# A change to a kernel

A Trainium2 kernel in raw Bass. Each change is traced through the code before it is run; then its result is given, and at the end why.

## The inputs

From the reference program:

~~~python
kernel_name = 'mk_seq_preln_d2_jaxref_r8_110f9f'
~~~

The reference program's inputs, by name, type and shape:

~~~text
L0_attn_hidden_states: float32 [2, 512, 512]
L0_attn_wq: float32 [4096, 512]
L0_attn_wk: float32 [1024, 512]
L0_attn_wv: float32 [1024, 512]
L0_attn_wo: float32 [512, 4096]
L0_ffn_gate_t: int32 [1792, 512]
L0_ffn_up_t: int32 [1792, 512]
L0_ffn_down_t: int32 [512, 1792]
L0_ffn_gate_s: float32 [1792]
L0_ffn_up_s: float32 [1792]
L0_ffn_down_s: float32 [512]
L1_attn_w_qkv: float32 [1536, 512]
L1_attn_b_qkv: float32 [1536]
L1_attn_w_out: float32 [512, 512]
L1_attn_b_out: float32 [512]
L1_ffn_A: float32 [64, 16, 512]
L1_ffn_B: float32 [64, 512, 16]
L1_ffn_Wr: float32 [64, 512]
~~~

## The kernel

This version passes the check below. Parts that the changes do not touch are left out, as marked.

~~~python
from contextlib import ExitStack
import numpy as np
import concourse.bass as bass
from concourse import mybir
P = 128
F32 = mybir.dt.float32
F32R = mybir.dt.float32r
I32 = mybir.dt.int32
ALU = mybir.AluOpType
ACT = mybir.ActivationFunctionType
BATCH, SEQ, D = 2, 512, 512
TOK = BATCH * SEQ
NT = TOK // P
DC = D // P
QT = SEQ // P
HEADS0, KV0, HD0 = 32, 8, 128
PER_KV = HEADS0 // KV0
# ... lines 18 to 22 left out
EPS = 1e-5
# ... lines 24 to 27 left out
class Model:
    def __init__(self, dram, x, ident, xT_hi, xT_lo, ident_in, ln_loaded, ln_semaphores, stats, moments):
        self.dram, self.x, self.ident = dram, x, ident
        self.xT_hi, self.xT_lo = xT_hi, xT_lo
        self.ident_in, self.ln_loaded, self.ln_semaphores = ident_in, ln_loaded, ln_semaphores
        self.stats, self.moments = stats, moments
def wait(engine, semaphore, value):
    if isinstance(value, int) and value <= 0:
        return
    engine.wait_ge(semaphore, value)
# ... lines 38 to 41 left out
LN_SEMAPHORES = ("stats_done", "moments_done", "var_done", "root_done", "inverse_done", "normal_done",
                 "turned_done", "hi_done", "lo_done")
def take_moments(nc, dve, m, number, t):
    stats_done, moments_done = m.ln_semaphores[:2]
    nc.vector.bn_stats(m.stats[:, t, :], m.x[:, t, :]).then_inc(stats_done, 1)
    dve.wait_ge(stats_done, number * NT + t + 1)
    nc.vector.bn_aggr(m.moments[:, t, :], m.stats[:, t, :]).then_inc(moments_done, 1)
class LayerNorm:
    def __init__(self, nc, m, ctx, number, normal, turned, load=None):
        self.nc, self.m, self.load, self.normal, self.turned = nc, m, load, normal, turned
        self.before, self.tiles_before = number, number * NT
# ... lines 53 to 116 stand in the diff
ROTATIONS = [x for x in PROJECTIONS if x[1] != "values"]
OUTPUTS = [x for s in range(GROUP) for x in
           ([(s, "out", 0), (s, "out", 1)] if SIDE[s] == "out" else []) + [(s, "attend", 0)]]
def attention0_phase(nc, m):
    dram = m.dram
    with ExitStack() as ctx:
        def sb(what, shape, dt=F32):
            return ctx.enter_context(nc.sbuf_tensor(f"a0_{what}", shape, dt))
        def pair(what, shape):
            return sb(f"{what}_hi", shape, F32R), sb(f"{what}_lo", shape, F32R)
        def sem(what):
            return ctx.enter_context(nc.semaphore(f"a0_{what}"))
        raw = sb("raw", [P, SLOTS, 512])
        zeros = sb("zeros", [P, 512])
        wq = pair("wq", [P, PER_KV, DC, HD0])
        wk = pair("wk", [P, DC, HD0])
        wv = pair("wv", [P, DC, HD0])
        wo = pair("wo", [P, PER_KV, D])
        keys = pair("keys", [P, BATCH, SEQ])
        values_turned = sb("values_turned", [P, SEQ])
        values = pair("values", [P, BATCH, QT, HD0])
        query = pair("query", [P, 4, SEQ])
# ... lines 139 to 146 left out
        total = sb("total", [P, 2, QT])
        inverse = sb("inverse", [P, 2, QT])
        probsT = pair("probsT", [P, 2, SEQ])
        attended = pair("attended", [P, BATCH, PER_KV, SEQ])
        ps_proj = ctx.enter_context(nc.psum_tensor("a0_ps_proj", [P, 2, 512], F32))
# ... lines 152 to 157 left out
        query_made, keys_made, values_made = sem("query_made"), sem("keys_made"), sem("values_made")
        rotation_scaled, rotation_added = sem("rotation_scaled"), sem("rotation_added")
        rotation_hi, rotation_split = sem("rotation_hi"), sem("rotation_split")
        values_copied, values_placed = sem("values_copied"), sem("values_placed")
        values_hi, values_split = sem("values_hi"), sem("values_split")
        score_made, first_scaled, score_masked = sem("score_made"), sem("first_scaled"), sem("score_masked")
        exp_done, total_inverted, probs_ready = sem("exp_done"), sem("total_inverted"), sem("probs_ready")
        turned, turned_hi, turned_split = sem("turned"), sem("turned_hi"), sem("turned_split")
        attend_made, attended_hi, attended_split = sem("attend_made"), sem("attended_hi"), sem("attended_split")
# ... lines 167 to 175 left out
        def values_count(g, s):
            return 2 * g + (2 if s == 1 else 3)
# ... lines 178 to 196 left out
        def projection_bank(g, s, what):
            return PROJECTIONS.index((s, what)) % 2
        def wait_projection_bank(pe, g, s, what):
            at = PROJECTIONS.index((s, what)) - 2
            gb = g if at >= 0 else g - 1
            sb_, before = PROJECTIONS[at]
# ... lines 203 to 206 left out
            else:
                wait(pe, rotation_scaled, rotation(gb, sb_, before))
        def wait_output_bank(pe, g, s, what, half):
            at = OUTPUTS.index((s, what, half)) - 2
            gb = g
            while True:
                if at < 0:
                    at, gb = at + len(OUTPUTS), gb - 1
                sb_, before, hb = OUTPUTS[at]
                if isinstance(gb, int) and gb < 0:
                    return
                if present(gb, sb_, before):
                    break
                at -= 2
            if before == "out":
                wait(pe, out_added, out_count(gb, sb_, hb))
            else:
                wait(pe, attended_split, GROUP * gb + sb_ + 1)
        norm = LayerNorm(nc, m, ctx, 0, [probs[:, k // 2, k % 2 * D:(k % 2 + 1) * D] for k in range(4)],
                         [ps[:, k, :] for ps in (ps_turn, ps_score) for k in range(2)], load=dram["x"])
# ... lines 227 to 239 stand in the diff
                wait(sp, piece_split, c - SLOTS + 1)
                fetch(c, what, which, 0)
            def group(g, last):
                for c, (what, which, _) in enumerate(PIECES):
                    if last and what != "wo":
                        continue
                    number = len(FIRST_PIECES) + c
                    done = len([x for x in PIECES[:c] if x[0] == "wo"]) if last else c
                    if last:
                        wait(sp, piece_split, len(FIRST_PIECES) + len(PIECES) * g + done)
                    else:
                        wait(sp, piece_split, len(PIECES) * g + number - SLOTS + 1)
# ... lines 252 to 256 left out
        def _(pool):
# ... lines 258 to 260 left out
            def split(number, count, landed, what, which):
                slot = number % SLOTS
                hi, lo = targets[what]
                if what in ("wq", "wo"):
                    hi, lo = hi[:, which], lo[:, which]
                if what == "wo":
                    src = raw[:, slot, :]
                else:
                    src = raw[:, slot, :].rearrange("p (c n) -> p c n", c=DC)
                    if what in ("wk", "wv"):
                        hi, lo = hi[:], lo[:]
                pool.wait_ge(raw_in[slot], 16 * landed)
                zero = zeros[:] if what == "wo" else zeros[:].rearrange("p (c n) -> p c n", c=DC)
                nc.gpsimd.tensor_tensor(hi, src, zero, ALU.add).then_inc(piece_hi, 1)
                pool.wait_ge(piece_hi, count + 1)
                nc.gpsimd.tensor_tensor(lo, src, hi.bitcast(F32), ALU.subtract).then_inc(piece_split, 1)
# ... lines 277 to 306 left out
            def group(g, last):
                for s in range(GROUP):
# ... lines 309 to 312 left out
                    for c, (what, which, step) in enumerate(PIECES):
# ... lines 314 to 317 left out
                        before = (2 if slot == 0 else 1) + len([x for x in range(c) if (len(FIRST_PIECES) + x) % SLOTS == slot])
                        if last:
                            done = len([x for x in PIECES[:c] if x[0] == "wo"])
                            before = (2 if slot == 0 else 1) + len(
# ... lines 322 to 325 left out
                        split(number, len(FIRST_PIECES) + len(PIECES) * g + done, 2 * g + before + 1, what, which)
                    if SIDE[s] == "keys" and present(g, s, "keys"):
                        split_rotated(g, s, "keys")
                    if present(g, s, "query"):
                        add_rotation(rotation(g, s, "query"))
            group(0, False)
            with pool.Fori(1, KV0 - 1) as g:
                group(g, False)
# ... lines 334 to 340 stand in the diff
                u = (s + 3) % GROUP
                b, j = u // PER_KV, u % PER_KV
                bank = projection_bank(g, s, "query")
                gq = g if s + 3 < GROUP else g + 1
                if chunks[0] == 0:
                    wait_projection_bank(pe, g, s, "query")
                    wait(pe, piece_split, weights_ready("wq", j, gq))
                for c in chunks:
                    last = product(nc, ps_proj[:, bank, :], (wq[0][:, j, c, :], wq[1][:, j, c, :]),
                                   (xT(m.xT_hi, c, b * SEQ, SEQ), xT(m.xT_lo, c, b * SEQ, SEQ)), c == 0, c == DC - 1)
                if chunks[-1] == DC - 1:
                    last.then_inc(query_made, 1)
# ... lines 353 to 360 left out
            def make_keys(g, s):
                b = 1 if s < 4 else 0
                bank = projection_bank(g, s, "keys")
                wait_projection_bank(pe, g, s, "keys")
                wait(pe, piece_split, weights_ready("wk", 0, g if b else g + 1))
                for c in range(DC):
                    last = product(nc, ps_proj[:, bank, :], (wk[0][:, c, :], wk[1][:, c, :]),
                                   (xT(m.xT_hi, c, b * SEQ, SEQ), xT(m.xT_lo, c, b * SEQ, SEQ)), c == 0, c == DC - 1)
                last.then_inc(keys_made, 1)
            def make_values(g, s):
                b = 1 if s < 4 else 0
                bank = projection_bank(g, s, "values")
                wait_projection_bank(pe, g, s, "values")
                wait(pe, piece_split, weights_ready("wv", 0, g if b else g + 1))
                for c in range(DC):
                    last = product(nc, ps_proj[:, bank, :], (wv[0][:, c, :], wv[1][:, c, :]),
                                   (xT(m.xT_hi, c, b * SEQ, SEQ), xT(m.xT_lo, c, b * SEQ, SEQ)), c == 0, c == DC - 1)
                last.then_inc(values_made, 1)
            def place_values(g, s):
                wait(pe, values_copied, values_count(g, s))
                for t in range(QT):
                    last = nc.tensor.transpose(ps_proj[:, projection_bank(g, s, "values"), t * P:(t + 1) * P],
                                               values_turned[:, t * P:(t + 1) * P], m.ident[:])
                last.then_inc(values_placed, 1)
            def score(g, s, i):
                u = (s + 1) % GROUP
                gu = g if s + 1 < GROUP else g + 1
                n = GROUP * gu + u
                b = u // PER_KV
                if i == 0:
                    wait(pe, rotation_split, query_rotation(gu, u))
                    if u == 0:
                        wait(pe, rotation_split, rotation(gu - 1, 4, "keys"))
                    elif u == PER_KV:
                        wait(pe, rotation_split, rotation(gu, 0, "keys"))
                wait(pe, score_masked, 4 * n + i - 1)
                q = (query[0][:, u % 4, i * P:(i + 1) * P], query[1][:, u % 4, i * P:(i + 1) * P])
                k = (keys[0][:, b, 0:P * (i + 1)], keys[1][:, b, 0:P * (i + 1)])
                product(nc, ps_score[:, i % 2, 0:P * (i + 1)], q, k, True, True).then_inc(score_made, 1)
# ... lines 400 to 434 left out
            def step(g, s):
# ... lines 436 to 455 left out
                if SIDE[s] == "values" and present(g, s, "values"):
                    place_values(g, s)
# ... lines 458 to 461 left out
                    turn(n, s, 3)
                if present(g, s, "query"):
                    make_query(g, s, [2, 3])
# ... lines 465 to 472 stand in the diff
                for s in range(GROUP):
                    step(g, s)
            for s in range(GROUP):
                step(KV0 - 1, s)
            for s in range(4):
                step(KV0, s)
# ... lines 479 to 485 stand in the diff
                slot = (s + 1) % 2
                at, w = SCORE_AT[i], P * (i + 1)
                dve.wait_ge(score_made, 4 * n + i + 1)
                if i > 0:
                    dve.sem_inc(wait_passed, 1)
                src = ps_score[:, i % 2, 0:w]
                if i == 0:
                    wait(dve, turned, 4 * (n - 1))
                    nc.vector.tensor_tensor(first_tile[:], src, unscale[:], ALU.mult).then_inc(first_scaled, 1)
                    dve.wait_ge(first_scaled, n + 1)
                    dve.sem_inc(wait_passed, 1)
                    src = first_tile[:]
                nc.vector.tensor_tensor_reduce(
                    out=probs[:, slot, at:at + w], in0=src, in1=causal[:, SEQ - w:SEQ], scale=-float(HD0) ** -0.5,
                    scalar=-LOWEST, op0=ALU.add, op1=ALU.min, accum_out=least[:, slot, i:i + 1]).then_inc(score_masked, 1)
            def split_turned(g, s, t):
# ... lines 502 to 504 left out
                nc.vector.tensor_tensor(probsT[1][:, t % 2, 0:w], ps_turn[:, t % 2, 0:w],
                                        probsT[0][:, t % 2, 0:w].bitcast(F32), ALU.subtract).then_inc(turned_split, 1)
            def rotate(g, s, what):
                bank = projection_bank(g, s, what)
                src = ps_proj[:, bank, :]
                cos, sin = (cos_q, sin_q) if what == "query" else (cos_k, sin_k)
                if what == "query":
                    dve.wait_ge(query_made, GROUP * g + s + 4)
                else:
                    dve.wait_ge(keys_made, 2 * g + (2 if s == 0 else 3))
                wait(dve, rotation_added, rotation(g, s, what) - 1)
# ... lines 516 to 521 stand in the diff
                    mask(g, s, 0)
                    mask(g, s, 1)
                if present(g, s, "attend"):
# ... lines 525 to 528 left out
                if side == "out":
                    b = 1 if s < 4 else 0
                    for h in range(2):
                        t = b * QT + 2 * (s % 2) + h
                        count = out_count(g, s, h)
                        dve.wait_ge(out_made, count)
                        wait(dve, out_added, count - QT)
                        nc.vector.tensor_tensor(m.x[:, t, :], ps_out[:, OUTPUTS.index((s, "out", h)) % 2, :],
                                                m.x[:, t, :], ALU.add).then_inc(out_added, 1)
                        if last_steps:
                            dve.wait_ge(out_added, count)
                            take_moments(nc, dve, m, 1, t)
                elif last_steps and s == 0:
                    dve.wait_ge(out_added, out_count(KV0 - 1, 7, 1))
                    for t in range(QT):
                        take_moments(nc, dve, m, 1, t)
                if present(g, s, "score"):
                    mask(g, s, 2)
                    mask(g, s, 3)
                if side == "keys":
                    rotate(g, s, "keys")
# ... lines 550 to 564 stand in the diff
                    b, j = s // PER_KV, s % PER_KV
# ... lines 566 to 573 stand in the diff
                for s in range(GROUP):
                    step(g, s)
            for s in range(GROUP):
                step(KV0 - 1, s)
            for s in range(4):
# ... lines 579 to 585 stand in the diff
                tile = probs[:, slot, SCORE_AT[i]:SCORE_AT[i + 1]]
                act.wait_ge(score_masked, 4 * n + i + 1)
                nc.scalar.activation(tile, tile, ACT.Exp, bias=least[:, slot, i:i + 1], scale=-1.0,
                                     accum_out=total[:, slot, i:i + 1]).then_inc(exp_done, 1)
            def round_turned(g, s, t):
                n = GROUP * g + s
                w = SEQ - t * P
                act.wait_ge(turned, 4 * n + t + 1)
                wait(act, attend_made, 4 * n + t - 1)
                nc.scalar.copy(probsT[0][:, t % 2, 0:w], ps_turn[:, t % 2, 0:w]).then_inc(turned_hi, 1)
            def round_rotated(g, s, what):
                act.wait_ge(rotation_added, rotation(g, s, what))
                if what == "query":
                    hi = query[0][:, (s + 3) % 4, :]
                    wait(act, score_made, 4 * (GROUP * g + s + 3 - 4) + 4)
                else:
                    b = 1 if s < 4 else 0
                    hi = keys[0][:, b, :]
                    wait(act, score_made, 4 * GROUP * g if b else 4 * (GROUP * g + PER_KV))
                nc.scalar.copy(hi, rotated[:]).then_inc(rotation_hi, 1)
            def step(g, s):
                n = GROUP * g + s
                if present(g, s, "score"):
                    exponent(g, s, 0)
                    exponent(g, s, 1)
                if present(g, s, "attend"):
                    round_turned(g, s, 0)
                    round_turned(g, s, 1)
                side = SIDE[s] if present(g, s, SIDE[s]) else None
                if side == "values":
                    act.wait_ge(values_made, values_count(g, s))
                    nc.scalar.copy(values_turned[:], ps_proj[:, projection_bank(g, s, "values"), :]).then_inc(values_copied, 1)
                if present(*step_before(g, s), "query"):
                    round_rotated(*step_before(g, s), "query")
                if present(g, s, "score"):
                    exponent(g, s, 2)
                    exponent(g, s, 3)
                if present(g, s, "attend"):
                    round_turned(g, s, 2)
                    round_turned(g, s, 3)
                if side == "values":
                    b = 1 if s < 4 else 0
                    act.wait_ge(values_placed, values_count(g, s))
                    wait(act, attend_made, 4 * GROUP * g if b else 4 * (GROUP * g + PER_KV))
                    nc.scalar.copy(values[0][:, b], ps_proj[:, projection_bank(g, s, "values"), :].rearrange(
                        "p (t d) -> p t d", t=QT)).then_inc(values_hi, 1)
                if side == "keys":
                    round_rotated(g, s, "keys")
                if present(g, s, "score"):
                    slot = (s + 1) % 2
                    act.wait_ge(total_inverted, n + 2)
                    for i in range(QT):
                        tile = probs[:, slot, SCORE_AT[i]:SCORE_AT[i + 1]]
                        nc.scalar.activation(tile, tile, ACT.Copy, scale=inverse[:, slot, i:i + 1]).then_inc(probs_ready, 1)
                if present(g, s, "attend"):
                    b, j = s // PER_KV, s % PER_KV
                    act.wait_ge(attend_made, 4 * n + 4)
# ... lines 643 to 649 stand in the diff
            with act.Fori(1, KV0 - 1) as g:
                for s in range(GROUP):
                    step(g, s)
            for s in range(GROUP):
                step(KV0 - 1, s)
def ffn0_phase(nc, m):
    dram = m.dram
    with ExitStack() as ctx:
        def sb(what, shape, dt=F32):
            return ctx.enter_context(nc.sbuf_tensor(f"f0_{what}", shape, dt))
        def pair(what, shape):
            return sb(f"{what}_hi", shape, F32R), sb(f"{what}_lo", shape, F32R)
        def sem(what):
            return ctx.enter_context(nc.semaphore(f"f0_{what}"))
# ... lines 664 to 684 left out
        norm = LayerNorm(nc, m, ctx, 1, [x[:, k, :] for x in (hidden, silu) for k in range(2)],
# ... lines 686 to 688 left out
        def _(sp):
# ... lines 690 to 692 left out
            def fetch(f, k):
                wait(sp, weights_split, 3 * f - 3)
                for w, name in enumerate(("gate", "up", "down")):
                    sp.dma_start(raw[:, k, w, :], dram[name][f]).then_inc(raw_in[k][w], 16)
# ... lines 697 to 701 left out
        def split_hi(act, f, k, use):
            for w, hi in enumerate((gate[0][:, k], up[0][:, k], down[0][:, f, :])):
# ... lines 704 to 709 left out
                nc.scalar.copy(hi, src).then_inc(weights_hi, 1)
        def split_lo(dve, f, k):
            for w, (hi, lo) in enumerate(((gate[0][:, k], gate[1][:, k]), (up[0][:, k], up[1][:, k]),
                                          (down[0][:, f, :], down[1][:, f, :]))):
                src = raw[:, k, w, :]
                if w < 2:
                    src = src.rearrange("p (c n) -> p c n", c=DC)
                dve.wait_ge(weights_hi, 3 * f + w + 1)
# ... lines 718 to 724 stand in the diff
                    split_hi(act, f + 1, 1 - k, use + k)
                for b in range(BATCH):
                    q = 2 * f + b
# ... lines 728 to 738 left out
                    nc.scalar.copy(hi, hidden[:, b, :]).then_inc(hidden_hi, 1)
# ... lines 740 to 747 left out
        def _(dve):
# ... lines 749 to 787 left out
        def _(pe):
# ... lines 789 to 799 left out
            def add_to_sums(f, k, first=False, last=False):
                pe.wait_ge(hidden_split, 2 * f + 1)
                for t in range(QT):
                    at = slice(t * P, (t + 1) * P)
                    mm = product(nc, ps_out[:, t, :], (hidden0[0][:, k, at], hidden0[1][:, k, at]),
                                 (down[0][:, f, :], down[1][:, f, :]), first, last)
                    if last:
# ... lines 807 to 813 stand in the diff
            add_to_sums(0, 0, first=True)
            make(1, 1, 1)
            with pe.Fori(1, FC // 2) as i:
# ... lines 817 to 829 left out
HPC = P // HD1
# ... lines 831 to 838 left out
def attention1_phase(nc, m):
    dram = m.dram
    with ExitStack() as ctx:
        def sb(what, shape, dt=F32):
            return ctx.enter_context(nc.sbuf_tensor(f"a1_{what}", shape, dt))
        def pair(what, shape):
            return sb(f"{what}_hi", shape, F32R), sb(f"{what}_lo", shape, F32R)
        def sem(what):
            return ctx.enter_context(nc.semaphore(f"a1_{what}"))
        raw = sb("raw", [P, 4, 512])
        zeros = sb("zeros", [P, 512])
        wq, wk, wv = pair("wq", [P, DC, P]), pair("wk", [P, DC, P]), pair("wv", [P, DC, P])
# ... lines 851 to 855 left out
        query, keys = pair("query", [P, SEQ]), pair("keys", [P, SEQ])
        stacked_q = sb("stacked_q", [P, BATCH, PAIRS, 2, SEQ], F32R)
        stacked_k = sb("stacked_k", [P, BATCH, PAIRS, SEQ], F32R)
        values_turned = sb("values_turned", [P, SEQ])
        values = sb("values", [P, BATCH, QT, HPC, 2, HD1], F32R)
# ... lines 861 to 863 left out
        total = sb("total", [P, 2, QT, 4])
        inverse = sb("inverse", [P, QT, 4])
# ... lines 866 to 875 left out
        raw_in = [sem(f"{w}_in") for w in ("wq", "wk", "wv", "wo")]
# ... lines 877 to 882 left out
        operand_hi, operand_split, values_hi = sem("operand_hi"), sem("operand_split"), sem("values_hi")
        score_made, score_masked, exp_done = sem("score_made"), sem("score_masked"), sem("exp_done")
        turned, turned_hi, turned_split, attend_made = sem("turned"), sem("turned_hi"), sem("turned_split"), sem("attend_made")
        total_inverted, attend_summed, result_made = sem("total_inverted"), sem("attend_summed"), sem("result_made")
# ... lines 887 to 939 left out
        norm = LayerNorm(nc, m, ctx, 2, [probs[:, k, 0:D] for k in range(4)],
# ... lines 941 to 943 left out
        def _(sp):
# ... lines 945 to 961 left out
            def load(c, what, of):
# ... lines 963 to 983 left out
        def _(pool):
# ... lines 985 to 1005 left out
            def split(landed, count, what):
                w = ("wq", "wk", "wv", "wo").index(what)
                pair_ = (wq, wk, wv, wo)[w]
                src, zero = raw[:, w, :], zeros[:]
                if what != "wo":
                    src, zero = (x.rearrange("p (c n) -> p c n", c=DC) for x in (src, zero))
                pool.wait_ge(raw_in[w], 16 * landed)
                nc.gpsimd.tensor_tensor(pair_[0][:], src, zero, ALU.add).then_inc(piece_hi, 1)
                pool.wait_ge(piece_hi, count)
                nc.gpsimd.tensor_tensor(pair_[1][:], src, pair_[0][:].bitcast(F32), ALU.subtract).then_inc(piece_split, 1)
# ... lines 1016 to 1037 left out
            pool.wait_ge(m.ln_semaphores[LN_SEMAPHORES.index("normal_done")], 3 * NT)
# ... lines 1039 to 1045 left out
        def _(pe):
# ... lines 1047 to 1068 left out
            def score(cu, u, i):
                n, b, j = STEPS1 * cu + u, u // HPC, u % HPC
                if i == 0 and j == 0:
                    wait(pe, stacked_q_in, 16 * DMAS_Q * (2 * cu + b + 1))
                    wait(pe, stacked_k_in, 16 * DMAS_K * (2 * cu + b + 1))
                wait(pe, score_masked, 4 * n + i - 1)
                nc.tensor.matmul(ps_score[:, i % 2, 0:P * (i + 1)], stacked_q[:, b, j // 2, j % 2, i * P:(i + 1) * P],
                                 stacked_k[:, b, j // 2, 0:P * (i + 1)], start=True, stop=True).then_inc(score_made, 1)
# ... lines 1077 to 1087 left out
            def attend(cu, u, part):
# ... lines 1089 to 1099 left out
                if part == 1:
                    last.then_inc(attend_made, 1)
            def turn_gathered(cu, u):
# ... lines 1103 to 1108 left out
                for t in range(QT):
                    last = nc.tensor.transpose(ps_back[:, t], gathered[:, t * P:(t + 1) * P], m.ident[:])
                last.then_inc(gathered_turned, 1)
            def turn_result(p):
                wait(pe, result_made, 2 * p + 2)
# ... lines 1114 to 1120 stand in the diff
                if turning:
                    turn(*turning, 0)
                    turn(*turning, 1)
                if scoring:
                    score(*scoring, 0)
                    score(*scoring, 1)
                if turning:
                    turn(*turning, 2)
                if attending:
                    attend(*attending, 0)
                if scoring:
                    score(*scoring, 2)
                    score(*scoring, 3)
                if attending:
                    attend(*attending, 1)
                if s % 4 == 0 and unit(*earlier(c, s, 1)[:2], 0):
                    turn_gathered(*earlier(c, s, 1)[:2])
                if result_period(c, s) is not None:
                    turn_result(result_period(c, s))
                if side(c, s):
                    side_work(c, s)
            each_chunk(pe, step)
        @block.vector
        def _(dve):
            norm.vector(dve)
            dve.wait_ge(consts_in, 16 * 3)
            def add_bias(c, s):
                what = side(c, s)
                of = c + 1 if what == "query" or s >= 8 else c
                add = bias[:, 0 if what == "query" else 1, bass.ds(of, 1)]
# ... lines 1151 to 1160 left out
            def mask(cu, u, i):
                n = STEPS1 * cu + u
                at, w = SCORE_AT[i], P * (i + 1)
                if i == 0:
                    wait(dve, turned, 3 * (n - 3))
                dve.wait_ge(score_made, 4 * n + i + 1)
                dve.sem_inc(wait_passed, 1)
                nc.vector.tensor_tensor_reduce(
                    out=probs[:, u % 4, at:at + w], in0=ps_score[:, i % 2, 0:w], in1=causal[:, SEQ - w:SEQ],
                    scale=-float(HD1) ** -0.5, scalar=-LOWEST, op0=ALU.add, op1=ALU.min,
                    accum_out=least[:, u % 4, i:i + 1]).then_inc(score_masked, 1)
# ... lines 1172 to 1176 left out
            def divide(cu, u):
                half, count = u // 4 % 2, 4 * cu + u // 4 + 1
# ... lines 1179 to 1187 left out
            def step(c, s):
# ... lines 1189 to 1224 left out
                if side1 == "spread":
                    b = batch_of(s1)
                    dve.wait_ge(values_hi, period(c1, s1) + 1)
                    heads = values[:, b].rearrange("p t j h d -> p (t j) h d")
                    nc.vector.tensor_tensor(heads[:, :, 1, :], ps_side[:].rearrange("p (n d) -> p n d", d=HD1),
                                            heads[:, :, 0, :].bitcast(F32), ALU.subtract).then_inc(side_read, 1)
                if result_period(c1, s1) is not None:
# ... lines 1232 to 1234 left out
                    nc.vector.scalar_tensor_tensor(attended[1][:], ps_back[:].rearrange("p t n -> p (t n)"), value_bias[:],
                                                   attended[0][:].bitcast(F32), ALU.add, ALU.subtract).then_inc(attended_split, 1)
                if scoring:
                    mask(*scoring, 2)
                    mask(*scoring, 3)
                if turning:
                    split_turned(*turning, 2)
# ... lines 1242 to 1248 stand in the diff
                tile = probs[:, u % 4, SCORE_AT[i]:SCORE_AT[i + 1]]
                if i == 0 and u % 4 == 0:
                    wait(act, total_inverted, 4 * cu + u // 4 - 1)
                act.wait_ge(score_masked, 4 * n + i + 1)
                nc.scalar.activation(tile, tile, ACT.Exp, bias=least[:, u % 4, i:i + 1], scale=-1.0,
                                     accum_out=total[:, u // 4 % 2, i, u % 4:u % 4 + 1]).then_inc(exp_done, 1)
            def round_turned(cu, u, t):
                n = STEPS1 * cu + u
                at = slice(TURNED_AT[t], TURNED_AT[t] + TURNED_WIDTH[t])
                if t == 0:
                    wait(act, attend_made, n - 1)
                act.wait_ge(turned, 3 * n + t + 1)
                nc.scalar.copy(probsT[0][:, u % 2, at], ps_turn[:, t, 0:TURNED_WIDTH[t]]).then_inc(turned_hi, 1)
            def gather(cu, u):
# ... lines 1263 to 1265 left out
                act.wait_ge(attend_made, STEPS1 * cu + u + 1)
                nc.scalar.copy(gathered[rows], ps_attend[0:2 * HD1]).then_inc(attend_read, 1)
# ... lines 1268 to 1273 left out
            def step(c, s):
# ... lines 1275 to 1302 left out
def moe_phase(nc, m, out):
    dram = m.dram
    with ExitStack() as ctx:
        def sb(what, shape, dt=F32):
            return ctx.enter_context(nc.sbuf_tensor(f"moe_{what}", shape, dt))
        def pair(what, shape):
            return sb(f"{what}_hi", shape, F32R), sb(f"{what}_lo", shape, F32R)
        def sem(what):
            return ctx.enter_context(nc.semaphore(f"moe_{what}"))
# ... lines 1312 to 1325 left out
        total, inverse = sb("total", [P, 2]), sb("inverse", [P, 2])
# ... lines 1327 to 1337 left out
        picked, exp_done, gates_made = sem("picked"), sem("exp_done"), sem("gates_made")
        ranks_gated, turned_hi, turned_split, added, stored = sem("ranks_gated"), sem("turned_hi"), sem("turned_split"), sem("added"), sem("stored")
        up_hi, up_split, zeros_set = sem("up_hi"), sem("up_split"), sem("zeros_set")
        norm = LayerNorm(nc, m, ctx, 3, [ranks[:, k // 2, k % 2 * D:(k % 2 + 1) * D] for k in range(4)],
# ... lines 1342 to 1346 left out
        def _(pool):
# ... lines 1348 to 1356 left out
        def _(sp):
# ... lines 1358 to 1367 left out
        def _(pe):
# ... lines 1369 to 1401 left out
            def make_out(t):
                if t >= 1:
                    pe.wait_ge(added, t)
                for k in range(KC):
                    if k % 4 == 0:
                        pe.wait_ge(turned_split, 2 * t + k // 4 + 1)
                        if t == 0:
# ... lines 1409 to 1415 stand in the diff
            for t in range(NT):
                turn(t)
                if t + 1 < NT:
# ... lines 1419 to 1421 left out
        def _(dve):
            def split_lo(i):
                src, (hi, lo), at, _ = pieces[i]
                dve.wait_ge(weights_hi, i + 1)
                nc.vector.tensor_tensor(lo[:, at], src, hi[:, at].bitcast(F32), ALU.subtract).then_inc(weights_split, 1)
# ... lines 1427 to 1466 left out
            for t in range(NT):
                if t + 1 < NT:
                    pick(t + 1)
                for half in range(2):
                    dve.wait_ge(turned_hi, 2 * t + half + 1)
                    nc.vector.tensor_tensor(ranksT[1][:, t % 2, 4 * half:4 * half + 4, :],
                                            ps_turn[:, half, :].rearrange("p (k n) -> p k n", k=4),
                                            ranksT[0][:, t % 2, 4 * half:4 * half + 4, :].bitcast(F32),
                                            ALU.subtract).then_inc(turned_split, 1)
# ... lines 1476 to 1478 left out
                nc.vector.tensor_tensor(m.x[:, t, :], ps_out[:], m.x[:, t, :], ALU.add).then_inc(added, 1)
        @block.scalar
        def _(act):
            def split_hi(i):
                src, (hi, _), at, landed = pieces[i]
                act.wait_ge(landed, 16)
                nc.scalar.copy(hi[:, at], src).then_inc(weights_hi, 1)
            def exponent(t):
                act.wait_ge(picked, 5 * t + 3)
# ... lines 1488 to 1494 stand in the diff
                act.wait_ge(scoresT_made, half + 1)
                nc.scalar.copy(scoresT[:, half * 512:(half + 1) * 512], ps_rank[0:EXPERTS, 1, half, :]).then_inc(scoresT_copied, 1)
            for i in range(3, 5):
                split_hi(i)
            exponent(0)
            for t in range(NT):
                if t + 1 < NT:
# ... lines 1502 to 1508 left out
def program(nc, dram, out):
    with ExitStack() as ctx:
        def sb(what, shape, dt=F32):
            return ctx.enter_context(nc.sbuf_tensor(what, shape, dt))
        m = Model(dram=dram, x=sb("x", [P, NT, D]), ident=sb("ident", [P, P]),
                  xT_hi=sb("xT_hi", [P, DC, TOK], F32R), xT_lo=sb("xT_lo", [P, DC, TOK], F32R),
                  ident_in=ctx.enter_context(nc.semaphore("ident_in")),
                  ln_loaded=[ctx.enter_context(nc.semaphore(f"ln_loaded{t}")) for t in range(NT)],
                  ln_semaphores=[ctx.enter_context(nc.semaphore(f"ln_{what}")) for what in LN_SEMAPHORES],
# ... lines 1518 to 1572 left out
def kernel(**inputs):
# ... lines 1574 to 1576 left out
    arrays, dram = {}, {}
    for name, a in {**lay_out(inputs), **shape_constants()}.items():
        arrays[f"in_{name}"] = np.ascontiguousarray(a)
        dram[name] = nc.dram_tensor(f"in_{name}", a.shape, mybir.dt.from_np(a.dtype), kind="ExternalInput").ap()
# ... lines 1581 to 1584 left out
~~~

## The check

Each version is built for the chip and then run in the instruction-level simulator with its race detector on. The run must end, and the outputs must be finite and agree with the reference within bounds. A version can fail by a data race, a semaphore race, a deadlock, NaN or inf, wrong values, a read of memory that it has not written, or a refusal by the build. The simulator fills memory that was never written with NaN and refuses most reads of bytes that still belong to an earlier tile. The race detector takes semaphore waits and drains, with what follows from them, as order. Queue order serves between TensorE's matmuls and transposes, except in the row-tile case below; on another engine it does not order a compute instruction's write after an earlier compute instruction's read, whatever the distance. It also counts as data races, when nothing orders them, two engines on one PSUM bank and 32-partition quadrant, reads included; two matmuls from different row tiles of one tiling mode into one bank and quadrant; and two Pool instructions in which different Q7 cores both read or both write the same 16 partitions, the cores being counted from each operand's start partition. A wait on an engine's compute instruction covers its earlier compute instructions. Most reads of SBUF or PSUM bytes last written under another tensor's name are refused, padding included.

## Change 1, to the kernel above

~~~diff
--- before.py
+++ after.py
@@ -53,64 +53,67 @@
         self.moments = m.moments
         self.shifted, self.deviation, self.inverse = (
             ctx.enter_context(nc.sbuf_tensor(f"ln{number}_{what}", [P, NT], F32)) for what in ("shifted", "deviation", "inverse"))
-    def sync(self, sp):
-        m = self.m
-        for t in range(NT):
-            sp.dma_start(m.x[:, t, :], self.load[t * P:(t + 1) * P, :]).then_inc(m.ln_loaded[t], 16)
-        sp.dma_start(m.ident[:], m.dram["ident"]).then_inc(m.ident_in, 16)
-    def vector(self, dve):
-        nc, m, before, tiles_before = self.nc, self.m, self.before, self.tiles_before
-        _, moments_done, var_done, root_done, inverse_done, normal_done, turned_done, hi_done, lo_done = m.ln_semaphores
+    def fetch(self, queue, t):
+        queue.dma_start(self.m.x[:, t, :], self.load[t * P:(t + 1) * P, :]).then_inc(self.m.ln_loaded[t], 16)
+    def normalise(self, dve, half):
+        nc, m, tiles_before, tiles = self.nc, self.m, self.tiles_before, slice(half * QT, (half + 1) * QT)
+        _, moments_done, var_done, root_done, inverse_done, normal_done, turned_done, _, _ = m.ln_semaphores
+        count = 2 * self.before + half + 1
         if self.load is not None:
-            for t in range(NT):
+            for t in range(half * QT, (half + 1) * QT):
                 dve.wait_ge(m.ln_loaded[t], 16)
                 take_moments(nc, dve, m, 0, t)
-        dve.wait_ge(moments_done, tiles_before + NT)
-        nc.vector.tensor_scalar(self.shifted[:], self.moments[:, :, 1], EPS, None, ALU.add).then_inc(var_done, 1)
-        dve.wait_ge(root_done, before + 1)
-        nc.vector.reciprocal(self.inverse[:], self.deviation[:]).then_inc(inverse_done, 1)
-        dve.wait_ge(inverse_done, before + 1)
-        def normalise(t):
-            if t >= 4:
+        dve.wait_ge(moments_done, tiles_before + (half + 1) * QT)
+        nc.vector.tensor_scalar(self.shifted[:, tiles], self.moments[:, tiles, 1], EPS, None, ALU.add).then_inc(var_done, 1)
+        dve.wait_ge(root_done, count)
+        nc.vector.reciprocal(self.inverse[:, tiles], self.deviation[:, tiles]).then_inc(inverse_done, 1)
+        dve.wait_ge(inverse_done, count)
+        for t in range(half * QT, (half + 1) * QT):
+            if half:
                 dve.wait_ge(turned_done, tiles_before + t - 3)
             nc.vector.tensor_scalar(self.normal[t % 4], m.x[:, t, :], self.moments[:, t, 0:1], self.inverse[:, t:t + 1],
                                     ALU.subtract, ALU.mult).then_inc(normal_done, 1)
-        for t in range(3):
-            normalise(t)
-        for t in range(NT):
+    def split(self, dve, half):
+        nc, m, tiles_before = self.nc, self.m, self.tiles_before
+        _, _, _, _, _, _, turned_done, hi_done, lo_done = m.ln_semaphores
+        for t in range(half * QT, (half + 1) * QT):
             dve.wait_ge(hi_done, tiles_before + t + 1)
             nc.vector.tensor_tensor(m.xT_lo[:, :, t * P:(t + 1) * P], self.turned[t % 4].rearrange("p (c n) -> p c n", c=DC),
                                     m.xT_hi[:, :, t * P:(t + 1) * P].bitcast(F32), ALU.subtract).then_inc(lo_done, 1)
-            if t + 3 < NT:
-                normalise(t + 3)
-        dve.wait_ge(turned_done, tiles_before + NT)
-    def scalar(self, act):
+        dve.wait_ge(turned_done, tiles_before + (half + 1) * QT)
+    def vector(self, dve):
+        for half in range(2):
+            self.normalise(dve, half)
+            self.split(dve, half)
+    def scalar(self, act, half):
         nc, m, before, tiles_before = self.nc, self.m, self.before, self.tiles_before
         _, _, var_done, root_done, _, _, turned_done, hi_done, _ = m.ln_semaphores
-        act.wait_ge(var_done, before + 1)
-        nc.scalar.activation(self.deviation[:], self.shifted[:], ACT.Sqrt).then_inc(root_done, 1)
-        for t in range(NT):
+        tiles = slice(half * QT, (half + 1) * QT)
+        act.wait_ge(var_done, 2 * before + half + 1)
+        nc.scalar.activation(self.deviation[:, tiles], self.shifted[:, tiles], ACT.Sqrt).then_inc(root_done, 1)
+        for t in range(half * QT, (half + 1) * QT):
             act.wait_ge(turned_done, tiles_before + t + 1)
             nc.scalar.copy(m.xT_hi[:, :, t * P:(t + 1) * P], self.turned[t % 4].rearrange("p (c n) -> p c n", c=DC)).then_inc(hi_done, 1)
-    def tensor(self, pe):
+    def tensor(self, pe, half):
         nc, m, tiles_before = self.nc, self.m, self.tiles_before
         _, _, _, _, _, normal_done, turned_done, _, lo_done = m.ln_semaphores
-        if self.load is not None:
+        if self.load is not None and half == 0:
             pe.wait_ge(m.ident_in, 16)
-        for t in range(NT):
+        for t in range(half * QT, (half + 1) * QT):
             pe.wait_ge(normal_done, tiles_before + t + 1)
-            if t >= 4:
+            if half:
                 pe.wait_ge(lo_done, tiles_before + t - 3)
             for c in range(DC):
                 last = nc.tensor.transpose(self.turned[t % 4][:, c * P:(c + 1) * P], self.normal[t % 4][:, c * P:(c + 1) * P], m.ident[:])
             last.then_inc(turned_done, 1)
-        pe.wait_ge(lo_done, tiles_before + NT)
+    def ready(self, pe, half):
+        pe.wait_ge(self.m.ln_semaphores[-1], self.tiles_before + (half + 1) * QT)
 GROUP = 2 * PER_KV
 UNITS = KV0 * GROUP
 SIDE = {0: "keys", 1: "values", 2: "out", 3: "out", 4: "keys", 5: "values", 6: "out", 7: "out"}
 PIECES = [("wk", 0, 1), ("wq", 0, 2), ("wv", 0, 2), ("wq", 1, 3), ("wo", 0, 4), ("wo", 1, 4), ("wo", 2, 5),
           ("wo", 3, 5), ("wq", 2, 6), ("wq", 3, 7)]
-FIRST_PIECES = [("wk", 0), ("wv", 0), ("wq", 0), ("wq", 1), ("wq", 2), ("wq", 3)]
+FIRST_PIECES = [("wk", 0), ("wq", 0), ("wv", 0), ("wq", 1), ("wq", 2), ("wq", 3)]
 SLOTS = 5
 PROJECTIONS = [(s, what) for s in range(GROUP) for what in
                ([SIDE[s]] if SIDE[s] != "out" else []) + ["query"]]
@@ -227,13 +230,16 @@
         block = ctx.enter_context(nc.Block())
         @block.sync
         def _(sp):
-            norm.sync(sp)
+            for t in range(QT):
+                norm.fetch(sp, t)
             def fetch(number, what, which, g):
                 slot = number % SLOTS
                 src = dram[what][g, which] if what in ("wq", "wo") else dram[what][g]
                 sp.dma_start(raw[:, slot, :], src).then_inc(raw_in[slot], 16)
             for c, (what, which) in enumerate(FIRST_PIECES):
-                if c == SLOTS:
+                if c == 1:
+                    sp.dma_start(m.ident[:], dram["ident"]).then_inc(m.ident_in, 16)
+                if c == 3:
                     for table, name in ((cos_q, "cos_q"), (sin_q, "sin_q"), (cos_k, "cos_k"), (sin_k, "sin_k"),
                                         (causal, "causal"), (unscale, "unscale")):
                         sp.dma_start(table[:], dram[name]).then_inc(consts_in, 16)
@@ -334,7 +340,8 @@
             group(KV0 - 1, True)
         @block.tensor
         def _(pe):
-            norm.tensor(pe)
+            norm.tensor(pe, 0)
+            norm.ready(pe, 0)
             def xT(part, c, at, size):
                 return part[:, c, at:at + size]
             def make_query(g, s, chunks):
@@ -465,8 +472,18 @@
                 if present(g, s, "attend"):
                     attend(g, s, 2)
                     attend(g, s, 3)
-            for s in (4, 5, 6, 7):
-                step(-1, s)
+            make_keys(-1, 4)
+            make_query(-1, 5, [0, 1, 2, 3])
+            make_values(-1, 5)
+            norm.tensor(pe, 1)
+            place_values(-1, 5)
+            make_query(-1, 6, [0, 1, 2, 3])
+            norm.ready(pe, 1)
+            score(-1, 7, 0)
+            score(-1, 7, 1)
+            make_query(-1, 7, [0, 1, 2, 3])
+            score(-1, 7, 2)
+            score(-1, 7, 3)
             for s in range(GROUP):
                 step(0, s)
             with pe.Fori(1, KV0 - 1) as g:
@@ -479,7 +496,9 @@
         @block.vector
         def _(dve):
             half = P // 2
-            norm.vector(dve)
+            norm.normalise(dve, 0)
+            norm.split(dve, 0)
+            norm.normalise(dve, 1)
             dve.wait_ge(consts_in, 16 * 6)
             def mask(g, s, i):
                 n = GROUP * g + s + 1
@@ -516,6 +535,14 @@
                 nc.vector.tensor_tensor(by_cos[:], src, cos[:], ALU.mult)
                 nc.vector.tensor_tensor(by_sin[0:half], src[half:P], sin[half:P], ALU.mult)
                 nc.vector.tensor_tensor(by_sin[half:P], src[0:half], sin[0:half], ALU.mult).then_inc(rotation_scaled, 1)
+            def split_values(g, s):
+                b = 1 if s < 4 else 0
+                dve.wait_ge(values_hi, values_count(g, s))
+                nc.vector.tensor_tensor(values[1][:, b], ps_proj[:, projection_bank(g, s, "values"), :].rearrange(
+                    "p (t d) -> p t d", t=QT), values[0][:, b].bitcast(F32), ALU.subtract).then_inc(values_split, 1)
+            def invert(g, s):
+                dve.wait_ge(exp_done, 4 * (GROUP * g + s + 1) + 4)
+                nc.vector.reciprocal(inverse[:, (s + 1) % 2, :], total[:, (s + 1) % 2, :]).then_inc(total_inverted, 1)
             def step(g, s):
                 n = GROUP * g + s
                 if present(g, s, "score"):
@@ -550,15 +577,11 @@
                 if present(g, s, "attend"):
                     split_turned(g, s, 2)
                 if present(g, s, "score"):
-                    dve.wait_ge(exp_done, 4 * (n + 1) + 4)
-                    nc.vector.reciprocal(inverse[:, (s + 1) % 2, :], total[:, (s + 1) % 2, :]).then_inc(total_inverted, 1)
+                    invert(g, s)
                 if present(g, s, "attend"):
                     split_turned(g, s, 3)
                 if side == "values":
-                    b = 1 if s < 4 else 0
-                    dve.wait_ge(values_hi, values_count(g, s))
-                    nc.vector.tensor_tensor(values[1][:, b], ps_proj[:, projection_bank(g, s, "values"), :].rearrange(
-                        "p (t d) -> p t d", t=QT), values[0][:, b].bitcast(F32), ALU.subtract).then_inc(values_split, 1)
+                    split_values(g, s)
                 if present(g, s, "query"):
                     rotate(g, s, "query")
                 if present(g, s, "attend"):
@@ -566,8 +589,17 @@
                     dve.wait_ge(attended_hi, n + 1)
                     nc.vector.tensor_tensor(attended[1][:, b, j, :], ps_out[:, OUTPUTS.index((s, "attend", 0)) % 2, :],
                                             attended[0][:, b, j, :].bitcast(F32), ALU.subtract).then_inc(attended_split, 1)
-            for s in (4, 5, 6, 7):
-                step(-1, s)
+            rotate(-1, 4, "keys")
+            rotate(-1, 5, "query")
+            norm.split(dve, 1)
+            split_values(-1, 5)
+            rotate(-1, 6, "query")
+            mask(-1, 7, 0)
+            mask(-1, 7, 1)
+            rotate(-1, 7, "query")
+            mask(-1, 7, 2)
+            mask(-1, 7, 3)
+            invert(-1, 7)
             for s in range(GROUP):
                 step(0, s)
             with dve.Fori(1, KV0 - 1) as g:
@@ -579,7 +611,11 @@
                 step(KV0, s)
         @block.scalar
         def _(act):
-            norm.scalar(act)
+            norm.fetch(act, 4)
+            norm.fetch(act, 5)
+            norm.fetch(act, 6)
+            norm.fetch(act, 7)
+            norm.scalar(act, 0)
             def exponent(g, s, i):
                 n = GROUP * g + s + 1
                 slot = (s + 1) % 2
@@ -643,7 +679,9 @@
                     wait(act, out_made, NT * g if b else NT * g - PER_KV)
                     nc.scalar.copy(attended[0][:, b, j, :],
                                    ps_out[:, OUTPUTS.index((s, "attend", 0)) % 2, :]).then_inc(attended_hi, 1)
-            for s in (4, 5, 6, 7):
+            round_rotated(-1, 4, "keys")
+            norm.scalar(act, 1)
+            for s in (5, 6, 7):
                 step(-1, s)
             for s in range(GROUP):
                 step(0, s)
@@ -718,7 +756,8 @@
                 nc.vector.tensor_tensor(lo, src, hi.bitcast(F32), ALU.subtract).then_inc(weights_split, 1)
         @block.scalar
         def _(act):
-            norm.scalar(act)
+            norm.scalar(act, 0)
+            norm.scalar(act, 1)
             split_hi(act, 0, 0, 1)
             def chunk(f, k, use, last=False):
                 if not last:
@@ -807,7 +846,9 @@
                         mm.then_inc(out_done, 1)
                     elif t == QT - 1:
                         mm.then_inc(summed, 1)
-            norm.tensor(pe)
+            norm.tensor(pe, 0)
+            norm.tensor(pe, 1)
+            norm.ready(pe, 1)
             make(0, 0, 0)
             make(0, 0, 1)
             make(1, 1, 0)
@@ -1114,7 +1155,9 @@
                 for t in range(QT):
                     last = nc.tensor.transpose(ps_back[:, t], result[:, t].rearrange("p j d -> p (j d)"), m.ident[:])
                 last.then_inc(result_turned, 1)
-            norm.tensor(pe)
+            norm.tensor(pe, 0)
+            norm.tensor(pe, 1)
+            norm.ready(pe, 1)
             pe.wait_ge(pick_in, 16)
             def step(c, s):
                 scoring, turning, attending = unit(c, s, 3), unit(c, s, 1), unit(c, s, 0)
@@ -1242,7 +1285,8 @@
             each_chunk(dve, step)
         @block.scalar
         def _(act):
-            norm.scalar(act)
+            norm.scalar(act, 0)
+            norm.scalar(act, 1)
             act.wait_ge(consts_in, 16 * 3)
             def exponent(cu, u, i):
                 n = STEPS1 * cu + u
@@ -1409,7 +1453,9 @@
                             pe.wait_ge(up_split, k + 4)
                     last = product(nc, ps_out[:], [x[:, t % 2, k, :] for x in ranksT], [x[:, k, :] for x in up], k == 0, k == KC - 1)
                 last.then_inc(out_made, 1)
-            norm.tensor(pe)
+            norm.tensor(pe, 0)
+            norm.tensor(pe, 1)
+            norm.ready(pe, 1)
             make_scores()
             rank(0)
             turn_scores()
@@ -1488,7 +1534,8 @@
                 if t >= 2:
                     act.wait_ge(gates_made, 4 * (t - 1))
                 nc.scalar.activation(expd[:, t % 2, :], scores[:, t % 2, :], ACT.Exp, bias=lowest[:, t % 2:t % 2 + 1]).then_inc(exp_done, 1)
-            norm.scalar(act)
+            norm.scalar(act, 0)
+            norm.scalar(act, 1)
             for i in range(3):
                 split_hi(i)
             for half in range(2):
~~~

### Trace

1. The hunks in order.
- LayerNorm: `sync` becomes `fetch`. The body is cut into halves: `normalise`, `split`, `scalar(act, half)`, `tensor(pe, half)`, `ready`. `var_done`, `root_done` and `inverse_done` now count two per norm. `FIRST_PIECES` swaps `wv` and the first `wq`.
- Sync block: fetches tiles 0 to 3, `ident` after the first piece, constants at c == 3.
- PE of attention0: first half, `ready`, then a hand-written prologue in place of `step(-1, 4..7)`.
- DVE of attention0: `normalise(0)`, `split(0)`, `normalise(1)`; new helpers `split_values` and `invert`; a hand-written prologue.
- ACT of attention0: fetches tiles 4 to 7, `norm.scalar(act, 0)`, then `round_rotated(-1, 4, "keys")`, `norm.scalar(act, 1)`, steps 5 to 7.
- ffn0, attention1, moe: both halves in sequence on ACT and PE, then `ready(pe, 1)`; DVE through `vector`.

2. Counts of the halved norm. `count = 2 * self.before + half + 1` gives 1 and 2 for norm 0, 3 and 4 for norm 1, 7 and 8 for norm 3. ACT waits `var_done` at `2 * before + half + 1`, the same numbers, and increments `root_done` once per half. `moments_done` is awaited at `tiles_before + (half + 1) * QT`: 4, then 8. The counts agree.

3. Can the plain sequence of the later phases run? In ffn0, DVE does `normalise(0)`: shifted, `var_done` 3, wait for `root_done` 3. ACT's `norm.scalar(act, 0)` answers with the first Sqrt, and its four copies wait for `turned_done`. DVE goes on to write four normal tiles, PE turns them, ACT rounds, DVE splits. DVE then enters `normalise(1)` and raises `var_done` to 4; ACT, past its four copies, is at the second Sqrt. PE in half 1 waits `lo_done` at `tiles_before + t - 3`, i.e. 1 to 4, all met by `split(0)`. This order runs through.

4. Buffers of attention0's second half. `normal[t % 4]` lies in `probs`, and tile 4 overwrites tile 0 after `turned_done` 1. `turned[2]` and `turned[3]` are `ps_score` banks 0 and 1. `score(-1, 7, 0)` writes `ps_score` bank 0 only after `norm.ready(pe, 1)`, which waits `lo_done` 8, itself behind the `hi_done` waits. `mask(-1, 7, 0)` writes `probs` slot 0 after `norm.split(dve, 1)`, whose last line waits for `turned_done` 8. That placement is ordered on both sides.

5. Projection banks in the prologue. The indices in `PROJECTIONS` are (4, keys) 6, (5, values) 8, (5, query) 9, (6, query) 10 and (7, query) 11, so the banks are 0, 0, 1, 0, 1. `make_values(-1, 5)` at index 8 reaches back to index 6, the keys, and so waits `rotation_scaled` for (4, keys). PE therefore stands before `norm.tensor(pe, 1)` until DVE has run `rotate(-1, 4, "keys")`. Is that rotation reachable by then?

6. DVE's order up to that rotation, from the hunk:
- `norm.normalise(dve, 0)`, `norm.split(dve, 0)`: met by ACT's `norm.scalar(act, 0)` and PE's first half.
- `norm.normalise(dve, 1)`: takes moments of tiles 4 to 7 from ACT-issued loads, writes `shifted[:, 4:8]`, raises `var_done` to 2, then executes `dve.wait_ge(root_done, count)` with count = 2 * 0 + 1 + 1 = 2.
- Only after this whole call come `dve.wait_ge(consts_in, 16 * 6)` and `rotate(-1, 4, "keys")`.

So the first rotation on DVE stands behind `root_done` ≥ 2.

7. Who raises `root_done` to 2? The only increment is in `LayerNorm.scalar`: `nc.scalar.activation(self.deviation[:, tiles], ..., ACT.Sqrt).then_inc(root_done, 1)`. `norm.scalar(act, 0)` gives 1. The second is in `norm.scalar(act, 1)`, which in ACT's stream follows `round_rotated(-1, 4, "keys")`.

8. What does `round_rotated(-1, 4, "keys")` need? Its first line is `act.wait_ge(rotation_added, rotation(g, s, what))`. The copy then reads `rotated[:]`, the sum of the rotation's products. The bodies of `rotation` and `add_rotation` are in lines left out. The printed uses bound them: DVE's `rotate` waits `rotation_added` at `rotation(g, s, what) - 1`, so the value is the ordinal of the rotation. This is the first rotation of the kernel, (-1, 4, keys), so the value is 1. A value of 0 would let ACT copy `rotated` before anything wrote it, which the passing version could not have survived.

9. Can `rotation_added` become 1 early? The printed Pool line is `add_rotation(rotation(g, s, "query"))`, and it adds the `by_cos` and `by_sin` that DVE writes. `rotation_scaled` is incremented only at the end of `rotate` on DVE. No rotation precedes (-1, 4, keys) on DVE, so Pool has nothing to add until DVE reaches it.

10. The cycle closes:
- DVE, in `normalise(1)`, waits `root_done` ≥ 2, holding 1.
- ACT, in `round_rotated(-1, 4, "keys")`, waits `rotation_added` ≥ 1, holding 0, with the second Sqrt behind it.
- Pool waits for the scaled products of the first rotation.
- DVE's `rotate(-1, 4, "keys")` lies behind its own wait.

Might ACT pass a waiting instruction? The Trainium skill's TensorE page states that ACT and DVE queues are strict FIFO; only TensorE pulls weight loads ahead. No reordering breaks the ring. PE finishes `make_keys(-1, 4)` and then stops at a later bank wait or at `normal_done` 5, and cannot help.

11. Could the old order have avoided this? There a single Sqrt covered all eight tiles and the complete norm preceded every rotation on both engines, so no such edge existed. The halving creates it.

12. Remaining places, briefly. `FIRST_PIECES` with `wq` second shifts the ordinals that `weights_ready` must return; that function is in left-out lines, and a wrong value there could only show where the weights are used. The constants at c == 3 precede the fourth weight fetch and need no earlier wait. The `ident` load is awaited through `m.ident_in` 16 in half 0. Nothing before the stop point shows an unordered pair: `normalise(1)` reads and writes columns 4 to 7 apart from the first half's, and its normal tiles are not yet written when it stalls.

13. Weighing. The ring among ACT, DVE and Pool is met on every schedule, during attention0's prologue and ahead of any use of the reordered weights that could yield wrong values. The forecast is that the run stops with DVE on `root_done` and ACT on `rotation_added`.

Verdict before the run: it deadlocks (chance of passing: 3 in 100).

### Result

The version deadlocked.

~~~text
DeadlockException: Deadlock detected!
simulate(): machine quiescent with 23 timeline(s) still parked — deadlock:
  core 0 I-182: parked on SemWait { wait: SyncWait { sync_type: semaphore, id: 131, ant_name: Some("a0_rotation_scaled"), wait_mode: sem_ge_imm, wait_value: Some(1), wait_reg: None }, receive_overhead_ns: 35 }
  core 0 I-2858: parked on SemWait { wait: SyncWait { sync_type: semaphore, id: 112, ant_name: Some("ln_root_done"), wait_mode: sem_ge_imm, wait_value: Some(2), wait_reg: None }, receive_overhead_ns: 7 }
  core 0 I-3962: parked on SemWait { wait: SyncWait { sync_type: semaphore, id: 132, ant_name: Some("a0_rotation_added"), wait_mode: sem_ge_imm, wait_value: Some(1), wait_reg: None }, receive_overhead_ns: 8 }
[cut]
~~~

## Trying a fix

Steps 6 to 10 found this fault. The printed waits match: `ln_root_done` for 2 is DVE in `normalise(1)`, `a0_rotation_added` for 1 is ACT in `round_rotated(-1, 4, "keys")`, and `a0_rotation_scaled` for 1 stands behind DVE's unreached first rotation. The rest is cut.

~~~diff
--- before.py
+++ after.py
@@ -499,5 +499,4 @@
             norm.normalise(dve, 0)
             norm.split(dve, 0)
-            norm.normalise(dve, 1)
             dve.wait_ge(consts_in, 16 * 6)
             def mask(g, s, i):
@@ -591,4 +590,5 @@
                                             attended[0][:, b, j, :].bitcast(F32), ALU.subtract).then_inc(attended_split, 1)
             rotate(-1, 4, "keys")
+            norm.normalise(dve, 1)
             rotate(-1, 5, "query")
             norm.split(dve, 1)
~~~

The key rotation now needs only the first half, the weights and the constants. Pool can add it, ACT can round it and reach the second Sqrt, and `normalise(1)` then gets its count. PE's second half still follows `make_values`, whose bank is free by then. Counts and buffers stay as they were. The risk is in left-out lines: Pool's prologue order and `weights_ready` after the swap in `FIRST_PIECES`. Both are likely sound, so a pass is expected. Chance of passing: 84 in 100.

The patched version passed the check.

The patched version passed in the simulator and was not run on a chip. The patch cures the fault: DVE now feeds the first key rotation before it waits for the second `root_done`, so no check is merely quieted. It gives up the early second-half moments and normalisation on DVE, which now follow `rotate(-1, 4, "keys")`; the halves stay. Issuing the second Sqrt on ACT before `round_rotated(-1, 4, "keys")` would be another place to mend.

## Why change 1 failed

The deciding rule comes from the code: an engine must not wait for an increment that stands, in another engine's stream, behind a wait which the first engine satisfies, directly or through further engines, only later. Here Pool stands between: ACT waits for Pool's `rotation_added`, and Pool waits for DVE's `rotation_scaled`. The Trainium skill's TensorE page supplies the other half, that ACT and DVE are strict FIFO. Before the change, one Sqrt covered all eight tiles and the whole norm preceded every rotation, which kept these lines apart.

A chip would hang too: the same semaphores and in-order queues apply (not run).

The trace in hindsight. The forecast was right, by the real cause. Steps 6, 7 and 8 decided it.

Step 3 is false in one number. For ffn0 it says PE waits `lo_done` "i.e. 1 to 4"; with `tiles_before` = 8 and t from 4 to 7 the waits are 9 to 12. The conclusion there stands, since `split(0)` brings the count to 12.

Steps 8 and 9 rested partly on left-out bodies of `rotation` and `add_rotation`; the failing run's parked wait confirms the value 1. Step 12 left `weights_ready` open. The patched version keeps the swap in `FIRST_PIECES` and passed, so the swap brought no fault that the check found. Step 13 is too wide where it puts the ring ahead of any use of the reordered weights: in PE's stream `make_query(-1, 5, [0, 1, 2, 3])`, which reads `wq`, stands before the bank wait of step 5. The verdict does not rest on that clause.

To carry over. When a norm is cut into halves interleaved with other work, list for each half which engine waits for which count, and check that no engine issues the awaited increment behind a wait that the waiting engine satisfies, itself or through a third engine, only later in its own stream.
